# A change to a kernel

A Trainium2 kernel in Tile for eight cores. Each change is traced through the code before it is run; then its result is given, and at the end why.

## The inputs

From the reference program:

~~~python
kernel_name = 'mk_sandwich_d1_jaxref_r4_64e541'
~~~

The reference program's inputs, by name, type and shape, before any split over the cores:

~~~text
L0_attn_x: bfloat16 [2, 2048, 256]
L0_attn_Wq: bfloat16 [256, 256]
L0_attn_Wk: bfloat16 [256, 256]
L0_attn_Wv: bfloat16 [256, 256]
L0_attn_Wo: bfloat16 [256, 256]
L0_attn_q_norm_w: bfloat16 [16]
L0_attn_k_norm_w: bfloat16 [16]
L0_ffn_w1_w: bfloat16 [1024, 256]
L0_ffn_w1_s: bfloat16 [1024]
L0_ffn_w2_w: bfloat16 [1024, 256]
L0_ffn_w2_s: bfloat16 [1024]
L0_ffn_h1_w: bfloat16 [1024, 1024]
L0_ffn_h1_s: bfloat16 [1024]
L0_ffn_h2_w: bfloat16 [1024, 1024]
L0_ffn_h2_s: bfloat16 [1024]
L0_ffn_w3_w: bfloat16 [256, 1024]
L0_ffn_w3_s: bfloat16 [256]
~~~

## The kernel

This version passes the check below.

~~~python
import contextlib
import functools
import numpy as np
import ml_dtypes
import concourse.bass as bass
import concourse.tile as tile
from concourse import mybir
from concourse.libnrt import (
    TRN2_NUM_CORES_PER_NODE,
    PhysicalAddress,
    get_dma_mask_from_physical,
    logical_to_physical_core_id,
)
from concourse.kernels.custom_comms.subchip_allgather import CoreProgram, Write, plan as quad_plan
ACT = mybir.ActivationFunctionType
ALU = mybir.AluOpType
F32 = mybir.dt.float32
BF16 = mybir.dt.bfloat16
T, D, H, HD = 2048, 256, 16, 16
NCH = 4
WCUT = (1536, 1280)
HID = 1024
ALL8 = ("core_a", "core_b", "hbm")
GROUPS = [list(range(8))]
def input_shard_spec():
    return {
        "L0_attn_x": ("core_a", None, None),
        "L0_ffn_w1_w": (ALL8, None),
        "L0_ffn_w1_s": (ALL8,),
        "L0_ffn_w2_w": (ALL8, None),
        "L0_ffn_w2_s": (ALL8,),
        "L0_ffn_h1_w": (ALL8, None),
        "L0_ffn_h1_s": (ALL8,),
        "L0_ffn_h2_w": (ALL8, None),
        "L0_ffn_h2_s": (ALL8,),
        "L0_ffn_w3_w": (None, ALL8),
    }
@functools.cache
def chip_plan():
    node = TRN2_NUM_CORES_PER_NODE
    phys = [logical_to_physical_core_id(lg, 0, trn_type="TRN2") for lg in range(node)]
    progs = {}
    for lg, ps in enumerate(phys):
        first = lg - lg % 8
        masks = [(pd, get_dma_mask_from_physical(ps, pd)) for pd in phys[first : first + 8]]
        taken, writes = 0, {}
        for pd, mask in sorted(masks, key=lambda m: bin(m[1]).count("1")):
            mine = [e for e in range(16) if (mask & ~taken) >> e & 1][:2]
            assert len(mine) == 2
            engines = sum(1 << e for e in mine)
            taken |= engines
            writes[pd] = Write(pd, engines)
        progs[ps] = CoreProgram(ps, lg % 8, tuple(writes[pd] for pd, _ in masks))
    return tuple(progs[ph] for ph in range(node))
def _tables():
    inv = 1.0 / 10000.0 ** (np.arange(0, HD, 2, dtype=np.float32) / HD)
    fr = np.outer(np.arange(T, dtype=np.float32), inv).astype(np.float32)
    c, s = np.cos(fr), np.sin(fr)
    cos = np.concatenate([c, c], 1)
    sin = np.concatenate([-s, s], 1)
    cs = np.stack([cos, sin], 1)
    cs = cs.reshape(4, 4, 4, 32, 2, HD).transpose(2, 1, 3, 0, 4, 5)
    cs = cs.reshape(4, 128, NCH * 2 * HD)
    key = np.arange(128)[None, None, :]
    q = np.arange(32)[None, :, None] + 32 * np.arange(4)[:, None, None]
    m = np.where(key > q, -30000.0, 0.0)
    m = np.tile(m[:, None], (1, 4, 1, 1)).reshape(4, 128, 128)
    ident = np.eye(128)
    rep = np.tile(np.eye(32)[None, :, None, :], (4, 1, 4, 1)).reshape(128, 128)
    per_core = np.concatenate([cs, m], 2)
    rows = np.stack([cos, sin], 1).reshape(16, 128, 2 * HD).transpose(1, 0, 2).reshape(128, 512)
    return (
        per_core.astype(np.float32).astype(ml_dtypes.bfloat16),
        np.concatenate([ident, rep], 1).astype(ml_dtypes.bfloat16),
        rows.astype(np.float32).astype(ml_dtypes.bfloat16),
    )
def kernel(tc, ins, outs):
    nc = tc.nc
    x = ins["L0_attn_x"]
    out = outs[0]
    pc_np, id_np, rt_np = _tables()
    pc_dram = nc.inline_tensor(pc_np, name="per_core_tables")
    id_dram = nc.inline_tensor(id_np, name="ident_tables")
    rt_dram = nc.inline_tensor(rt_np, name="row_tables")
    ET = mybir.EngineType
    I32 = mybir.dt.int32
    pid = nc.sync.partition_id()
    r = nc.sync.snap(pid % 4)
    with tc.sbuf_pool(name="const", bufs=1) as const, tc.sbuf_pool(name="work", bufs=2) as work:
        nc.scalar.preload_act_table_set("natural_log_exp_and_others")
        nw = const.tile([128, 2, HD], BF16, name="nw")
        for n, w in enumerate(("q", "k")):
            nc.gpsimd.dma_start(
                out=nw[:, n, :], in_=ins[f"L0_attn_{w}_norm_w"][:].partition_broadcast(128)
            )
        xt = const.tile([128, NCH, D], BF16, name="xt")
        xv = x[0, :, :].rearrange("(j i r t) d -> r j i t d", j=4, i=4, r=4, t=32)
        tabs = const.tile([128, 128 + 128], BF16, name="tabs")
        idt = const.tile([128, 256], BF16, name="idt")
        nc.scalar.dma_start(out=idt[:], in_=id_dram[:, :])
        wqkv = const.tile([128, 2, 768], BF16, name="wqkv")
        for n, w in enumerate(("Wq", "Wk", "Wv")):
            nc.scalar.dma_start(
                out=wqkv[:, :, n * 256 : (n + 1) * 256],
                in_=ins["L0_attn_" + w][:, :].rearrange("(k p) o -> p k o", p=128),
            )
        for j in range(NCH):
            nc.sync.dma_start(
                out=xt[:, j, :],
                in_=xv[bass.ds(r, 1), j].rearrange("a i t d -> (a i) t d"),
            )
            if j == 0:
                nc.sync.dma_start(
                    out=tabs[:], in_=pc_dram[bass.ds(r, 1), :, :].rearrange("a p f -> (a p) f")
                )
        wo = const.tile([128, 2, 256], BF16, name="wo")
        wn = const.tile([128, 2816], BF16, name="wn")
        sc = const.tile([128, 6], BF16, name="sc")
        nc.sync.dma_start(out=wn[:, 0:256], in_=ins["L0_ffn_w1_w"][:, :])
        nc.sync.dma_start(out=wn[:, 256:512], in_=ins["L0_ffn_w2_w"][:, :])
        nc.sync.dma_start(out=wn[:, 512:1536], in_=ins["L0_ffn_h1_w"][:, :])
        nc.sync.dma_start(out=wn[:, 1536:2560], in_=ins["L0_ffn_h2_w"][:, :])
        nc.sync.dma_start(
            out=wn[:, 2560:2816].rearrange("p (k o) -> p k o", k=2),
            in_=ins["L0_ffn_w3_w"][:, :].rearrange("(k p) o -> p k o", p=128),
        )
        nc.sync.dma_start(out=wo[:], in_=ins["L0_attn_Wo"][:, :].rearrange("(k p) o -> p k o", p=128))
        for n, s in enumerate(("w1", "w2", "h1", "h2")):
            nc.gpsimd.dma_start(out=sc[:, n : n + 1], in_=ins[f"L0_ffn_{s}_s"][:].unsqueeze(1))
        nc.gpsimd.dma_start(out=sc[:, 4:6], in_=ins["L0_ffn_w3_s"][:].rearrange("(k p) -> p k", p=128))
        ident = idt[:, 0:128]
        irep = idt[:, 128:256].rearrange("p (g t) -> p g t", g=4)
        cs = tabs[:, 0:128].rearrange("p (j c d) -> p j c d", j=4, c=2)
        mk = tabs[:, 128:256]
        kr = [const.tile([128, 4, 4, 128], BF16, name=f"kr{j}") for j in range(NCH)]
        kt = [const.tile([128, 4, 4, 4, 32], BF16, name=f"kt{j}") for j in range(NCH)]
        vt = [const.tile([128, 4, H * 17], BF16, name=f"vt{j}") for j in range(NCH)]
        qt = const.tile([128, NCH, 4, 128], BF16, name="qt")
        snd = [const.tile([128, 512 + H * 17], BF16, name=f"snd{j}") for j in range(NCH)]
        qk = [const.tile([128, 2, H, 32], BF16, name=f"qk{j}") for j in range(NCH)]
        rope = const.tile([128, NCH, 2, 2, HD], BF16, name="rope")
        nws = const.tile([128, 2, HD], BF16, name="nws")
        wall = [const.tile([128, 8, n], BF16, name=f"wall{k}") for k, n in enumerate(WCUT)]
        wsnd = [const.tile([128, n], BF16, name=f"wsnd{k}") for k, n in enumerate(WCUT)]
        negm = const.tile([128, NCH, H], BF16, name="negm")
        x1 = const.tile([128, NCH, D], F32, name="x1")
        ao = const.tile([128, NCH, D], BF16, name="ao")
        yo = const.tile([128, NCH, D], BF16, name="yo")
        eps6 = const.tile([128, 1], F32, name="eps6")
        eps5 = const.tile([128, 1], F32, name="eps5")
        nc.vector.memset(eps6[:], 1e-6)
        nc.vector.memset(eps5[:], 1e-5)
        nc.vector.memset(negm[:], 0.0)
        for j in range(NCH):
            nc.vector.memset(kr[j][:], 0.0)
        for j in range(NCH):
            nc.gpsimd.memset(qk[j][:, :, :, 16:32], 0.0)
            nc.gpsimd.memset(qk[j][:, 1, :, 16:17], 1.0)
            nc.gpsimd.memset(snd[j][:, 512:].rearrange("p (h e) -> p h e", e=17)[:, :, 16:17], 1.0)
        flag = const.tile([128, 1], I32, name="flag")
        def norm_weights():
            nw2 = work.tile([128, 2, HD], F32, name="nw2")
            nmx = work.tile([128, 2], F32, name="nmx")
            nc.vector.tensor_mul(nw2[:], nw[:], nw[:])
            nc.vector.tensor_reduce(nmx[:], nw2[:], mybir.AxisListType.X, ALU.max)
            nc.vector.tensor_scalar(flag[:], nmx[:, 0:1], nmx[:, 1:2], 225.0, ALU.mult, ALU.is_gt)
            nc.vector.tensor_copy(nws[:, :, 0:8], nw[:, :, 8:16])
            nc.vector.tensor_copy(nws[:, :, 8:16], nw[:, :, 0:8])
            rope_tables(rope[:], cs, NCH)
        def rope_tables(dst, tab, rows):
            for c, w in enumerate((nw, nws)):
                nc.vector.tensor_mul(
                    dst[:, :, c],
                    tab[:, :, c, :].unsqueeze(2).to_broadcast([128, rows, 2, HD]),
                    w[:].unsqueeze(1).to_broadcast([128, rows, 2, HD]),
                )
        def rstd_of(dst, var, eps, scale=1.0):
            nc.scalar.activation(dst, var, ACT.Ln, bias=eps[:], scale=scale)
            nc.scalar.activation(dst, dst, ACT.Exp, scale=-0.5)
        def rstd_dve(var, n, scale, eps, tag):
            c = 0.703952253
            sv = 1.0 / (0.5 * c**3) ** 2
            v = work.tile([128, n], F32, name=f"v_{tag}")
            y = work.tile([128, n], F32, name=f"y_{tag}")
            a = work.tile([128, n], F32, name=f"a_{tag}")
            nc.vector.tensor_scalar(v[:], var, sv * scale, sv * eps, ALU.mult, ALU.add)
            nc.vector.tensor_scalar(
                y[:].bitcast(I32), v[:].bitcast(I32), -0.5, float(0x5F1FFFF9), ALU.mult, ALU.add
            )
            for k in (2.38924456, 3.0 / c**2):
                if n == 1:
                    nc.vector.scalar_tensor_tensor(a[:], y[:], v[:], y[:], ALU.mult, ALU.mult)
                else:
                    nc.vector.tensor_mul(a[:], y[:], y[:])
                    nc.vector.tensor_mul(a[:], a[:], v[:])
                nc.vector.scalar_tensor_tensor(y[:], a[:], k, y[:], ALU.subtract, ALU.mult)
            return y
        def ln(dst, src, tag, act=False):
            st = work.tile([128, 6], F32, name=f"st_{tag}")
            mv = work.tile([128, 2], F32, name=f"mv_{tag}")
            nc.vector.bn_stats(st[:], src)
            nc.vector.bn_aggr(mv[:], st[:])
            if act:
                y = work.tile([128, 1], F32, name=f"rs_{tag}")
                rstd_of(y[:], mv[:, 1:2], eps5)
            else:
                y = rstd_dve(mv[:, 1:2], 1, 1.0, 1e-5, tag)
            nc.vector.tensor_scalar(dst, src, mv[:, 0:1], y[:], ALU.subtract, ALU.mult)
        def head_rstd(uqk, act):
            u = uqk[:].rearrange("p n h d -> p (n h) d")
            sq = work.tile([128, 2 * H, HD], BF16, name="sq")
            if act:
                nc.scalar.activation(sq[:], u, ACT.Square)
            else:
                nc.vector.tensor_mul(sq[:], u, u)
            ss = work.tile([128, 2 * H], F32, name="ss")
            nc.vector.tensor_reduce(ss[:], sq[:], mybir.AxisListType.X, ALU.add)
            if act:
                rs = work.tile([128, 2 * H], F32, name="rsqk")
                rstd_of(rs[:], ss[:], eps6, scale=1.0 / HD)
            else:
                rs = rstd_dve(ss[:], 2 * H, 1.0 / HD, 1e-6, "qk")
            return rs
        def norm_rope(dst, uqk, rs, rp):
            u = uqk[:].rearrange("p n h d -> p (n h) d")
            un = work.tile([128, 2, H, HD], BF16, name="un")
            nc.vector.tensor_tensor(
                un[:].rearrange("p n h d -> p (n h) d"),
                u,
                rs[:].unsqueeze(2).to_broadcast([128, 2 * H, HD]),
                ALU.mult,
            )
            t1 = work.tile([128, 2, H, HD], BF16, name="t1")
            t2 = work.tile([128, 2, H, HD], BF16, name="t2")
            nc.vector.tensor_mul(t1[:], un[:], rp[:, 0].unsqueeze(2).to_broadcast([128, 2, H, HD]))
            for hf in range(2):
                o = slice(hf * 8, hf * 8 + 8)
                i = slice(8 - hf * 8, 16 - hf * 8)
                nc.vector.tensor_mul(
                    t2[:, :, :, o],
                    un[:, :, :, i],
                    rp[:, 1, :, o].unsqueeze(2).to_broadcast([128, 2, H, 8]),
                )
            nc.vector.tensor_add(dst[:, :, :, 0:16], t1[:], t2[:])
        def heads_transposed(tq, src):
            for g in range(4):
                nc.tensor.transpose(
                    tq[:, g, :], src[:, 4 * g : 4 * g + 4, :].rearrange("p h d -> p (h d)"), ident
                )
        qp = quad_plan(4, 0)
        xp = chip_plan()
        cc_kv, w_inc = {}, {}
        def to_dst(w, ap, sem):
            pa = PhysicalAddress.from_phys(w.dst)
            return bass.Dst(ap, rid=pa.rid, pnc=pa.pnc, write_sem=sem.sem)
        def send_kv(cc, chunks):
            for arm in tc.SwitchCoreId([ET.Pool], n=128):
                me = qp[arm.pa.phys]
                o = me.rank
                for n in chunks:
                    trs = []
                    for w in me.writes:
                        dst = lambda ap: to_dst(w, ap, cc.sems[n])
                        pieces = [
                            (
                                [snd[n][32 * hh : 32 * hh + 17, 0:512]],
                                [dst(kr[n][32 * hh : 32 * hh + 17, o, :, :].rearrange("p g t -> p (g t)"))],
                            )
                            for hh in range(4)
                        ]
                        for i in range(4):
                            pieces.append(
                                ([snd[n][32 * i : 32 * i + 32, 512:]], [dst(vt[n][32 * o : 32 * o + 32, i, :])])
                            )
                        trs.append(bass.RemoteDMATransfer(dma_engine_mask=w.engines, pieces=pieces))
                    cc.remote_dma_fused(trs)
        def send_w(cc, k):
            w_inc[k] = cc.remote_dma_broadcast_einops(
                wall[k][:], wsnd[k][:], remote_sem=cc.sems[NCH + k], repeat="R p f -> S p R f"
            )
        def wait_kv(cc, j):
            cc.wait_inc(cc.sems[j], 16, acquire=[kr[j][:], vt[j][:]])
            for g in range(4):
                nc.vector.tensor_copy(
                    kt[j][:, g].rearrange("p i o t -> p o i t"),
                    kr[j][:, :, g, :].rearrange("p o (i t) -> p o i t", i=4),
                )
        def wait_w(cc, k):
            cc.wait_inc(cc.sems[NCH + k], w_inc[k], acquire=[wall[k][:]])
        every = [const.tile([128, 2, 4, D], BF16, name=f"every{j}") for j in range(NCH)]
        def gather(j):
            with tc.collective(replica_groups=GROUPS, shared_outs=[every[j][:]], sems=1, stream=f"o{j}") as cc:
                for arm in tc.SwitchCoreId([ET.Pool], n=128):
                    me = xp[arm.pa.phys]
                    b, o = me.rank // 4, me.rank % 4
                    trs = []
                    for rank, w in enumerate(me.writes):
                        pa = PhysicalAddress.from_phys(w.dst)
                        dst = lambda ap: bass.Dst(ap, rid=pa.rid, pnc=pa.pnc, write_sem=cc.sems[0].sem)
                        if rank == 0:
                            pieces = [
                                (
                                    [yo[32 * i : 32 * i + 32, j, :]],
                                    [dst(every[j][32 * o : 32 * o + 32, b, i, :])],
                                )
                                for i in range(4)
                            ]
                        else:
                            pieces = [([yo[32 * o : 32 * o + 2, j, 0:16]], [dst(every[j][32 * o : 32 * o + 2, b, 0, 0:16])])]
                        trs.append(bass.RemoteDMATransfer(dma_engine_mask=w.engines, pieces=pieces))
                    cc.remote_dma_fused(trs)
                cc.wait_inc(cc.sems[0], 16, acquire=[every[j][:]])
            for b in range(2):
                (nc.scalar if b and j == 3 else nc.sync).dma_start(
                    out=out[b, :, :].rearrange("(j i p) d -> j p i d", j=4, i=4)[j], in_=every[j][:, b]
                )
        def row_maxima():
            unsafe = nc.values_load(
                flag[0:1, 0:1],
                engines=[ET.SP, ET.PE, ET.Activation, ET.DVE],
                min_val=0,
                max_val=1,
            )
            with (
                tc.sbuf_pool(name="mx", bufs=1) as mp,
                tc.If(unsafe > 0),
            ):
                rt = mp.tile([128, 16, 2, HD], BF16, name="rt")
                rr = mp.tile([128, 16, 2, 2, HD], BF16, name="rr")
                nc.sync.dma_start(out=rt[:].rearrange("p n c d -> p (n c d)"), in_=rt_dram[:, :])
                rope_tables(rr[:], rt[:], 16)
                ka = mp.tile([128, 4, T], BF16, name="ka")
                qa = mp.tile([128, NCH, 4, 128], BF16, name="qa")
                buf = mp.tile([128, 2, H, 32], BF16, name="buf")
                nc.vector.memset(buf[:], 0.0)
                cm = mp.tile([128, 4, 128], F32, name="cm")
                nc.vector.memset(cm[:], 0.0)
                for i in range(4):
                    rows = slice(32 * i, 32 * i + 32)
                    nc.vector.tensor_copy(cm[rows, i, :], mk[rows, :])
                    if i < 3:
                        nc.vector.memset(cm[rows, i + 1 :, :], -30000.0)
                for n in range(16 + NCH):
                    if n < 16:
                        xs = mp.tile([128, D], BF16, name="xs")
                        nc.sync.dma_start(out=xs[:], in_=x[0, 128 * n : 128 * n + 128, :])
                        src, rp = xs[:], rr[:, n]
                    else:
                        src, rp = xt[:, n - 16, :], rope[:, n - 16]
                    xm = mp.tile([128, D], BF16, name="xm")
                    ln(xm[:], src, "x", True)
                    tp = ft([128, 2, 128], BF16)
                    for k in range(2):
                        nc.tensor.transpose(tp[:, k, :], xm[:, k * 128 : (k + 1) * 128], ident)
                    xmt = mp.tile([128, 2, 128], BF16, name="xmt")
                    nc.vector.tensor_copy(xmt[:], tp[:])
                    uqk = ft([128, 2, H, HD], F32)
                    for k in range(2):
                        nc.tensor.matmul(uqk[:], xmt[:, k, :], wqkv[:, k, 0:512], start=k == 0, stop=k == 1)
                    norm_rope(buf, uqk, head_rstd(uqk, True), rp)
                    tq = st([128, 4, 128], BF16)
                    heads_transposed(tq, buf[:, 1 if n < 16 else 0])
                    if n < 16:
                        nc.vector.tensor_copy(ka[:, :, 128 * n : 128 * n + 128], tq[:])
                    else:
                        nc.vector.tensor_copy(qa[:, n - 16], tq[:])
                for j in range(NCH):
                    for h in range(H):
                        g, rows = h // 4, slice(32 * (h % 4), 32 * (h % 4) + 32)
                        mj = mp.tile([128, NCH], F32, name="mj")
                        for kj in range(j + 1):
                            sm = st([128, 512], F32)
                            nc.tensor.matmul(
                                sm[:], qa[rows, j, g, :], ka[rows, g, 512 * kj : 512 * kj + 512], start=True, stop=True
                            )
                            if kj == j:
                                md = mp.tile([128, 512], F32, name="md")
                                nc.vector.tensor_add(md[:], sm[:], cm[:].rearrange("p i t -> p (i t)"))
                            nc.vector.tensor_reduce(
                                mj[:, kj : kj + 1], (md if kj == j else sm)[:], mybir.AxisListType.X, ALU.max
                            )
                        m1 = mp.tile([128, 1], F32, name="m1")
                        nc.vector.tensor_reduce(m1[:], mj[:, 0 : j + 1], mybir.AxisListType.X, ALU.max)
                        nc.vector.tensor_scalar(negm[:, j, h : h + 1], m1[:], -1.0, None, ALU.mult)
        def project_v(j, xnt, pf, copy):
            uv = pf([128, H, HD], F32)
            for k in range(2):
                nc.tensor.matmul(uv[:], xnt[:, k, :], wqkv[:, k, 512:768], start=k == 0, stop=k == 1)
            copy(snd[j][:, 512:].rearrange("p (h e) -> p h e", e=17)[:, :, 0:16], uv[:])
        def project_qk(xnt, pf):
            uqk = pf([128, 2, H, HD], F32)
            for k in range(2):
                nc.tensor.matmul(uqk[:], xnt[:, k, :], wqkv[:, k, 0:512], start=k == 0, stop=k == 1)
            return uqk
        def normed(j, act):
            xn = work.tile([128, D], BF16, name="xn")
            ln(xn[:], xt[:, j, :], "x", act)
            return xn
        def x_transposed(xn, copy):
            tp = ft([128, 2, 128], BF16)
            for k in range(2):
                nc.tensor.transpose(tp[:, k, :], xn[:, k * 128 : (k + 1) * 128], ident)
            xnt = work.tile([128, 2, 128], BF16, name="xnt")
            copy(xnt[:], tp[:])
            return xnt
        def keys(j, pq):
            tk = pq([128, 4, 128], BF16)
            heads_transposed(tk, qk[j][:, 1])
            nc.vector.tensor_copy(snd[j][:, 0:512], tk[:].rearrange("p g t -> p (g t)"))
        def qkv(j):
            xn = normed(j, False)
            yield "lag", 3.0
            xnt = x_transposed(xn, nc.vector.tensor_copy)
            yield "pe", 0.2, 0.9
            yield "lag", 0.9
            project_v(j, xnt, ft, nc.vector.tensor_copy)
            yield "pe", 0.3, 0.9
            up = project_qk(xnt, ft)
            uqk = const.tile([128, 2, H, HD], F32, name="uqk")
            nc.vector.tensor_copy(uqk[:], up[:])
            norm_rope(qk[j], uqk, head_rstd(uqk, False), rope[:, j])
            yield "pe", 0.6, 1.2
            yield "lag", 6.0
            keys(j, ft)
            yield "pe", 0.3, 0.9
        def queries(j, pq):
            nc.vector.tensor_copy(qk[j][:, 0, :, 16], negm[:, j, :])
            tq = pq([128, 4, 128], BF16)
            heads_transposed(tq, qk[j][:, 0])
            nc.vector.tensor_copy(qt[:, j], tq[:])
        with (
            tc.psum_pool(name="ps_s", bufs=3) as pss,
            tc.psum_pool(name="ps_o", bufs=1) as pso,
            tc.psum_pool(name="ps_f", bufs=1) as psf,
            contextlib.ExitStack() as stack,
        ):
            ft = lambda shape, dt: psf.tile(shape, dt, name="f")
            ot = lambda shape, dt: pso.tile(shape, dt, name="o_ps")
            st = lambda shape, dt: pss.tile(shape, dt, name="s_ps")
            inbound = contextlib.ExitStack()
            cc_done = inbound.close
            cc_kv[0] = inbound.enter_context(
                tc.collective(
                    replica_groups=GROUPS,
                    shared_outs=[a[:] for a in kr + vt + wall],
                    sems=NCH + len(WCUT),
                    stream="in",
                )
            )
            cc = cc_kv[0]
            with tc.manual_schedule(engines={ET.Pool, ET.DVE, ET.Activation}):
                for n, (a, b) in enumerate(
                    ((0, 256), (256, 512), (512, 1536), (1536, 2560), (2560, 2688), (2688, 2816))
                ):
                    nc.gpsimd.tensor_scalar(
                        wn[:, a:b], wn[:, a:b], sc[:, n : n + 1], 0.5 if n == 1 else 1.0, ALU.mult, ALU.mult
                    )
                for j in range(NCH):
                    nc.gpsimd.memset(every[j][:], 0.0)
                def prepare(k):
                    lo = sum(WCUT[:k])
                    for b in range(0, WCUT[k] // 128, 8):
                        m = min(8, WCUT[k] // 128 - b)
                        tw = st([128, m, 128], BF16)
                        for q in range(m):
                            c = lo + 128 * (b + q)
                            nc.tensor.transpose(tw[:, q, :], wn[:, c : c + 128], ident)
                        nc.scalar.copy(
                            wsnd[k][:, 128 * b : 128 * (b + m)], tw[:].rearrange("p a b -> p (a b)")
                        )
                copy = nc.scalar.copy
                xn0 = normed(0, True)
                norm_weights()
                xnt0 = x_transposed(xn0, copy)
                xn1 = normed(1, True)
                u0 = project_qk(xnt0, st)
                rs0 = head_rstd(u0, True)
                xnt1 = x_transposed(xn1, copy)
                project_v(0, xnt0, ot, copy)
                norm_rope(qk[0], u0, rs0, rope[:, 0])
                u1 = project_qk(xnt1, st)
                rs1 = head_rstd(u1, True)
                keys(0, st)
                prepare(0)
                project_v(1, xnt1, ot, copy)
                norm_rope(qk[1], u1, rs1, rope[:, 1])
                keys(1, st)
                prepare(1)
                send_kv(cc, (0, 1))
                for k in range(2):
                    send_w(cc, k)
            row_maxima()
            fp = stack.enter_context(tc.sbuf_pool(name="ffn", bufs=2))
            gp = stack.enter_context(tc.sbuf_pool(name="glu", bufs=1))
            ptp = stack.enter_context(tc.sbuf_pool(name="pt", bufs=3))
            order = tc.manual_schedule(engines={ET.PE, ET.Activation, ET.Pool})
            order.__enter__()
            wait_kv(cc, 0)
            queries(0, st)
            wait_kv(cc, 1)
            queries(1, st)
            wait_w(cc, 0)
            def late_chunk(j):
                yield from qkv(j)
                send_kv(cc, (j,))
                queries(j, ft)
                yield "pe", 0.3, 0.9
                yield "lag", 7.5
                if j == 2:
                    wait_w(cc, 1)
                wait_kv(cc, j)
                if j == 3:
                    cc_done()
            acts, bank = {}, [ft]
            def scores(j, kb, pt):
                kj, ki = kb // 4, kb % 4
                lo = 32 * ki if kj == j else 0
                nq = 128 - lo
                sp = [pss.tile([128, 2, 512], F32, name="s_ps") for _ in range(2)]
                for g in range(4):
                    for hh in range(4):
                        rows = slice(32 * hh, 32 * hh + 32)
                        nc.tensor.matmul(
                            sp[hh // 2][:, hh % 2, g * nq : (g + 1) * nq],
                            kt[kj][rows, g, ki, :, :].rearrange("p o t -> p (o t)"),
                            qt[rows, j, g, lo:128],
                            start=g == 0,
                            stop=kj != j and g == 3,
                        )
                if kj == j:
                    for hh in range(4):
                        rows = slice(32 * hh, 32 * hh + 32)
                        nc.tensor.matmul(
                            sp[hh // 2][:, hh % 2, 0 : 4 * nq].rearrange("p (g q) -> p g q", g=4)[:, :, 0:32],
                            mk[rows, :],
                            irep[rows],
                            start=False,
                            stop=True,
                        )
                for u in range(2):
                    nc.scalar.activation(
                        pt[:, 2 * u : 2 * u + 2, :, lo:128],
                        sp[u][:, :, 0 : 4 * nq].rearrange("p b (g q) -> p b g q", g=4),
                        ACT.Exp,
                        scale=0.25,
                    )
            def values(j, kb, pt, o_ps):
                kj, ki = kb // 4, kb % 4
                last = kb == 4 * j + 3
                for hh in range(4):
                    for g in range(4):
                        h = 4 * g + hh
                        nc.tensor.matmul(
                            o_ps[:, h, :],
                            pt[:, hh, g, :],
                            vt[kj][:, ki, h * 17 : h * 17 + 17],
                            start=kb == 0 and h == 0,
                            stop=last and h == 15,
                        )
                if last:
                    rl = work.tile([128, H], F32, name="rl")
                    nc.vector.reciprocal(rl[:], o_ps[:, :, 16])
                    nc.vector.tensor_tensor(
                        ao[:, j, :].rearrange("p (h d) -> p h d", d=HD),
                        o_ps[:, :, 0:16],
                        rl[:].unsqueeze(2).to_broadcast([128, H, HD]),
                        ALU.mult,
                    )
            def transposed(src, name):
                tp = ft([128, 2, 128], BF16)
                for k in range(2):
                    nc.tensor.transpose(tp[:, k, :], src[:, k * 128 : (k + 1) * 128], ident)
                dst = work.tile([128, 2, 128], BF16, name=name)
                nc.vector.tensor_copy(dst[:], tp[:])
                return dst
            def project(j):
                yield "lag", 1.3
                aot = transposed(ao[:, j, :], "aot")
                yield "pe", 0.2, 0.9
                yield "lag", 0.9
                wo_ps = ft([128, D], F32)
                for k in range(2):
                    nc.tensor.matmul(wo_ps[:], aot[:, k, :], wo[:, k, :], start=k == 0, stop=k == 1)
                ws = work.tile([128, D], F32, name="ws")
                nc.vector.tensor_copy(ws[:], wo_ps[:])
                yl = work.tile([128, D], F32, name="yl")
                ln(yl[:], ws[:], "wo")
                nc.vector.tensor_add(x1[:, j, :], yl[:], xt[:, j, :])
                xn = work.tile([128, D], BF16, name="xn2")
                ln(xn[:], x1[:, j, :], "x1")
                yield "pe", 0.3, 0.9
                yield "lag", 6.5
                acts["x", j] = transposed(xn[:], "xnt2")
                yield "pe", 0.2, 0.9
                yield "lag", 0.9
            def glu(j):
                xnt = acts["x", j]
                a1 = fp.tile([128, 8, 128], BF16, name="a1")
                for hf in range(2):
                    for n in range(2):
                        p = bank[0]([128, 4, 128], F32)
                        for o in range(4):
                            for k in range(2):
                                nc.tensor.matmul(
                                    p[:, o, :],
                                    wall[0][:, 4 * hf + o, n * 256 + k * 128 : n * 256 + k * 128 + 128],
                                    xnt[:, k, :],
                                    start=k == 0,
                                    stop=k == 1,
                                )
                        if n == 0:
                            h1 = gp.tile([128, 4, 128], F32, name="h1")
                            nc.vector.tensor_copy(h1[:], p[:])
                            th = gp.tile([128, 4, 128], F32, name="th")
                            nc.scalar.activation(th[:], h1[:], ACT.Tanh, scale=0.5)
                            sl = gp.tile([128, 4, 128], F32, name="sl")
                            nc.vector.scalar_tensor_tensor(sl[:], th[:], 1.0, h1[:], ALU.add, ALU.mult)
                            yield "pe", 0.53, 1.2
                            yield "lag", 2.0
                        else:
                            nc.vector.tensor_mul(a1[:, 4 * hf : 4 * hf + 4, :], sl[:], p[:])
                            yield "pe", 0.53, 1.4
                yield "lag", 1.4
                acts["a1", j] = a1
            def hidden(j, layer):
                src = acts[f"a{layer + 1}", j]
                if j < 3:
                    pre = fp.tile([128, 8, 128], F32, name="pre")
                else:
                    dst = fp.tile([128, 8, 128], BF16, name=f"a{layer + 2}")
                for hf in range(2):
                    p = bank[0]([128, 4, 128], F32)
                    for o in range(4):
                        for k in range(8):
                            base = 128 * k + 512 * (1 - layer)
                            nc.tensor.matmul(
                                p[:, o, :],
                                wall[layer][:, 4 * hf + o, base : base + 128],
                                src[:, k, :],
                                start=k == 0,
                                stop=k == 7,
                            )
                        if o < 3:
                            yield "hold", 0.53, 0
                    if j < 3:
                        nc.vector.tensor_copy(pre[:, 4 * hf : 4 * hf + 4, :], p[:])
                    else:
                        nc.scalar.activation(dst[:, 4 * hf : 4 * hf + 4, :], p[:], ACT.Gelu)
                    yield "pe", 0.53, 1.2
                if j < 3:
                    acts["pre", j] = pre
                    yield "lag", 1.2
                    yield "gelu", layer
                else:
                    acts[f"a{layer + 2}", j] = dst
                    yield "lag", 0.8
            def gelu(j, layer):
                dst = fp.tile([128, 8, 128], BF16, name=f"a{layer + 2}")
                nc.scalar.activation(dst[:], acts["pre", j][:], ACT.Gelu)
                acts[f"a{layer + 2}", j] = dst
            def down(j):
                a3 = acts["a3", j]
                f_ps = ft([128, D], F32)
                for k in range(8):
                    nc.tensor.matmul(f_ps[:], a3[:, k, :], wall[1][:, k, 1024:1280], start=k == 0, stop=k == 7)
                fs = work.tile([128, D], F32, name="ws")
                nc.vector.tensor_copy(fs[:], f_ps[:])
                yl = work.tile([128, D], F32, name="yl")
                ln(yl[:], fs[:], "f")
                nc.vector.tensor_add(yo[:, j, :], yl[:], x1[:, j, :])
                yield "pe", 1.1, 0.9
                gather(j)
            def row_chunk(j):
                yield from project(j)
                yield from glu(j)
                yield from hidden(j, 0)
                yield from hidden(j, 1)
                yield from down(j)
            class Filler:
                def __init__(self):
                    self.t = 0.0
                    self.tasks = []
                    self.held = None
                    self.behind = 2.0
                    self.room = 0.0
                    self.single, self.free = True, 0.0
                def add(self, j):
                    self.tasks.append([j, row_chunk(j), self.t, None, 0.0])
                def step(self):
                    if self.held is None and self.t < self.free:
                        return None
                    for task in [self.held] if self.held else list(self.tasks):
                        while task[3] is None and task[2] <= self.t:
                            what, *arg = next(task[1], ("end",))
                            if what == "end":
                                self.tasks.remove(task)
                                break
                            if what == "lag":
                                task[2] = max(task[2], task[4] + arg[0])
                            elif what == "gelu":
                                task[3] = arg[0]
                            else:
                                self.held = task if what == "hold" else None
                                task[4] = self.t + arg[0]
                                if self.single:
                                    self.free = task[4] + arg[1]
                                return arg[0]
                    return None
                def fill(self, span, own):
                    start = self.t
                    self.room = min(self.room, 0.6) + span - own
                    while self.room > 0.25:
                        cost = self.step()
                        if cost is None:
                            break
                        self.room -= cost
                        self.t += cost
                    self.t = max(self.t + own, start + span)
                def require(self, key):
                    for task in list(self.tasks):
                        if task[0] == key:
                            for _ in task[1]:
                                pass
                            self.tasks.remove(task)
                def window(self):
                    did = [t for t in self.tasks if t[3] is not None]
                    for n, t in enumerate(did):
                        gelu(t[0], t[3])
                        t[2], t[3] = self.t + self.behind + 2.0 + n, None
                def finish(self):
                    while self.tasks:
                        cost = self.step()
                        if cost is not None:
                            self.t += cost
                        elif any(t[3] is not None for t in self.tasks):
                            self.window()
                        elif self.tasks:
                            self.t = min(t[2] for t in self.tasks)
            blocks = [(j, kb) for j in range(NCH) for kb in range(4 * (j + 1))]
            windows = {(2, 3), (3, 0), (3, 10)}
            fill = Filler()
            for j in (2, 3):
                fill.tasks.append([("send", j), late_chunk(j), 9.0 * (j - 2), None, 9.0 * (j - 2)])
            pts, o_tiles = {}, {}
            for n in range(len(blocks) + 1):
                span = 0.4
                if n < len(blocks):
                    j, kb = blocks[n]
                    if kb == 0 and j > 1:
                        fill.require(("send", j))
                    pt = pts[n] = ptp.tile([128, 4, 4, 128], BF16, name="pt")
                    lo = 32 * (kb % 4) if kb // 4 == j else 0
                    if lo:
                        nc.vector.memset(pt[:, :, :, 0:lo], 0.0)
                    scores(j, kb, pt)
                    span = 0.1 + 1.71 * (128 - lo) / 128
                    if (j, kb) in windows:
                        fill.window()
                        span += 3.5
                    fill.fill(span, 1.15)
                if n > 0:
                    pj, pkb = blocks[n - 1]
                    if pkb == 0:
                        o_tiles[pj] = pso.tile([128, H, 17], F32, name="o_ps")
                    values(pj, pkb, pts.pop(n - 1), o_tiles[pj])
                    if pkb == 4 * pj + 3:
                        fill.add(pj)
            fill.behind, fill.single, fill.free = 0.5, False, 0.0
            bank[0] = st
            fill.finish()
            order.__exit__(None, None, None)
~~~

## The check

Each version is built for the chip and then run in the instruction-level simulator with its race detector on. The run must end, and the outputs must be finite and agree with the reference within bounds. A version can fail by a data race, a semaphore race, a deadlock, NaN or inf, wrong values, a read of memory that it has not written, or a refusal by the build. The simulator fills memory that was never written with NaN and refuses most reads of bytes that still belong to an earlier tile. Tile gives a tile its slot at its first write; tiles of one tag take their slots in the order in which the code first writes them, while other ready work may be reordered; a deadlock over slots is found when the kernel is built.

## Change 1, to the kernel above

~~~diff
--- before.py
+++ after.py
@@ -493,7 +493,7 @@
             fp = stack.enter_context(tc.sbuf_pool(name="ffn", bufs=2))
             gp = stack.enter_context(tc.sbuf_pool(name="glu", bufs=1))
             ptp = stack.enter_context(tc.sbuf_pool(name="pt", bufs=3))
-            order = tc.manual_schedule(engines={ET.PE, ET.Activation, ET.Pool})
+            order = tc.manual_schedule(engines={ET.PE, ET.Activation, ET.Pool, ET.DVE})
             order.__enter__()
             wait_kv(cc, 0)
             queries(0, st)
@@ -595,6 +595,9 @@
                 yield "lag", 0.9
             def glu(j):
                 xnt = acts["x", j]
+                while acts.get("busy"):
+                    yield "wait", 0.3
+                acts["busy"] = True
                 a1 = fp.tile([128, 8, 128], BF16, name="a1")
                 for hf in range(2):
                     for n in range(2):
@@ -614,12 +617,13 @@
                             th = gp.tile([128, 4, 128], F32, name="th")
                             nc.scalar.activation(th[:], h1[:], ACT.Tanh, scale=0.5)
                             sl = gp.tile([128, 4, 128], F32, name="sl")
+                            yield "pe", 0.53, 1.2
+                            yield "lag", 2.2
+                        else:
                             nc.vector.scalar_tensor_tensor(sl[:], th[:], 1.0, h1[:], ALU.add, ALU.mult)
-                            yield "pe", 0.53, 1.2
-                            yield "lag", 2.0
-                        else:
                             nc.vector.tensor_mul(a1[:, 4 * hf : 4 * hf + 4, :], sl[:], p[:])
                             yield "pe", 0.53, 1.4
+                acts["busy"] = False
                 yield "lag", 1.4
                 acts["a1", j] = a1
             def hidden(j, layer):
@@ -695,7 +699,9 @@
                             if what == "end":
                                 self.tasks.remove(task)
                                 break
-                            if what == "lag":
+                            if what == "wait":
+                                task[2] = self.t + arg[0]
+                            elif what == "lag":
                                 task[2] = max(task[2], task[4] + arg[0])
                             elif what == "gelu":
                                 task[3] = arg[0]
~~~

### Trace

1. The hunks in order:
 - `order` now also fixes the order of DVE.
 - `glu` gains a lock, `acts["busy"]`, tested by `yield "wait", 0.3` and set before `a1`.
 - The `scalar_tensor_tensor` writing `sl` moves from the n=0 branch to the n=1 branch, and the lag goes from 2.0 to 2.2. Tags touched: `h1`, `th`, `sl` (one slot each) and bank `f` or `s_ps`.
 - The lock is dropped after the last "pe".
 - `step` handles "wait" by setting `task[2] = self.t + arg[0]`.
 No shape, semaphore count or pool size changes.

2. Is the moved instruction legal and fed? It reads `th` (written by `nc.scalar.activation(th[:], h1[:], ACT.Tanh...)`) and `h1`, Python locals of the n=0 trip of the same `hf`. It writes `sl`, which the next line reads together with `p`. Operands are SBUF for the first; the second has one PSUM input, as the Trainium skill's PSUM page permits (at most one). Same-engine read-after-write of `sl` needs a semaphore by the VectorE page; Tile tracks that dependency. Closed.

3. Can one-slot `h1`, `th`, `sl` cause a cycle now? `h1` stays live over a yield to the moved read. Another chunk's `h1` copy in that gap would sit earlier on DVE than the read that frees the slot: a deadlock. `while acts.get("busy")` bars every other `glu` there. Within one chunk, hf=1 writes `h1` after hf=0's n=1 trip has issued its read. Closed by the lock.

4. Can the lock spin for ever? "wait" puts `task[2]` past `self.t`, so the inner while leaves and the holder can go on. The holder meets only "pe" and "lag" until `acts["busy"] = False`; "gelu" and "hold" come later, in `hidden`. `finish` advances to the minimum `t[2]`. `require` drains only `("send", j)` tasks, which never enter `glu`. Closed.

5. Does the changed timing let `require` drain a late chunk while `hidden` holds bank `f`? By hand: n=0 ends at t=1.81, n=2 at 4.54, n=4 at 7.50 (chunk 0 added). At n=7 chunk 0 issues its first transposes. At n=12 (t=18.79) `require(("send", 2))` finds chunk 0 still in `project`, nothing held. Chunk 0 enters `glu` at n=19 (t=34.96); lag 2.2 ends at 37.69, and n=1 goes at n=21 (38.58). At n=24 (t=42.56) `require(("send", 3))` finds chunk 0 between its halves of `glu`; `held` is None and `f` has been read. Its first hold is at n=27. Closed.

6. Later trips: chunk 0's `hidden(0)` runs n=27 to 32, waits for gelu at n=33 and gets it at n=34 in window (3,10). Chunk 1 starts `glu` at n=34 (65.36). `finish` begins at 78.78 with chunk 0 midway in `hidden(1)`, chunk 1 after one `glu` piece, and chunks 2 and 3 fresh.

7. Two-slot tags in `finish`: can three `xnt2`, `xn2`, `a1` or `pre` be live? Chunk 1 finishes `glu` near 84.7. Chunks 2 and 3 issue `wo` near 83.1 and 83.4, then lag 6.5 holds their `transposed` to about 89.9 and 90.2, so only their two `xnt2` are live. `xn2` likewise has two. Chunk 2 takes the lock; chunk 3 waits. Chunk 1's `a1` is consumed by `hidden(0)`, first in the list, before chunk 3's `a1`. Chunk 0's last `pre` is read by the window near 82.4. No third tile.

8. DVE order elsewhere: `pt` memset at block n needs the slot of n-3, whose `values` was issued at trip n-2. `o_ps` is read at `last` before the next chunk's first `values`. `f` tiles are copied out before each ordinary yield; holds exclude other fill tasks. `uqk` is consumed before its yield. Every wait thus points back in program order.

9. Cross-core: DVE can stall at the `kt` copies in `wait_kv`. The matching `send_kv(cc, (j,))` precedes it in every core's order, and its inputs precede that. `cc_done()` runs by n=24, before `gather(0)`, which is reached in `finish`. No core's send comes after a wait that depends on it. The engine of `wait_inc` is not shown, but no ordering found turns on it.

10. Values: the same arithmetic on the same operands; only order moved. The riskiest access is the delayed read of one-slot `h1`, closed by `while acts.get("busy")`. No fault stands; the forecast is a pass, with the remaining doubt on a slot cycle under fixed DVE order.

Verdict before the run: it passes the check (chance of passing: 87 in 100).

### Result

The version passed the check.

## Why change 1 passed

A near version deadlocked:

~~~text
concourse.bass_interp.DeadlockException: Deadlock detected!
Tile h1_4980 (needed by I-4981, InstTensorCopy from kernel.py::613) is waiting for a slot of tag 'h1' (without tag= or offset=, a tile's tag is its name) of pool 'glu' (bufs=1); all of that tag's slots are held by h1_4965.
If the tiles on a line above must be live at the same time, raise bufs= for their tag or give some of them another tag.
Core 0, ins I-4983, InstActivation from kernel.py::615 deadlocked waiting for instruction I-4981, InstTensorCopy from kernel.py::613 to complete in instruction I-4983
[cut]
~~~

From that version to this one:

~~~diff
--- before.py
+++ after.py
@@ -596,4 +596,7 @@
             def glu(j):
                 xnt = acts["x", j]
+                while acts.get("busy"):
+                    yield "wait", 0.3
+                acts["busy"] = True
                 a1 = fp.tile([128, 8, 128], BF16, name="a1")
                 for hf in range(2):
@@ -621,4 +624,5 @@
                             nc.vector.tensor_mul(a1[:, 4 * hf : 4 * hf + 4, :], sl[:], p[:])
                             yield "pe", 0.53, 1.4
+                acts["busy"] = False
                 yield "lag", 1.4
                 acts["a1", j] = a1
@@ -696,5 +700,7 @@
                                 self.tasks.remove(task)
                                 break
-                            if what == "lag":
+                            if what == "wait":
+                                task[2] = self.t + arg[0]
+                            elif what == "lag":
                                 task[2] = max(task[2], task[4] + arg[0])
                             elif what == "gelu":
~~~

The weak place is the gap that the change opens inside `glu`. With DVE in `manual_schedule`, its instructions run in the order written. The `scalar_tensor_tensor` that reads `th` and `h1` now comes after the yield in the n == 0 branch, while pool `glu` has `bufs=1`. A second chunk's copy into `h1` written in that gap would precede on DVE the read that frees its slot.

`while acts.get("busy")`, with `acts["busy"] = True` before `a1` and `False` after the last "pe", keeps every other `glu` out of the gap. The holder's next `h1` copy is written only after its own read. "wait" moves `task[2]` past `self.t`, so the holder goes on.

The near version lacks these lines. Its message shows `h1_4980`, needed by copy I-4981, waiting for the slot held by `h1_4965`, and activation I-4983 waiting for I-4981. The message names no chunks. A recount makes the first clash likely between chunks 2 and 3 in `finish`: chunk 2's `h1` copy at t=91.425, chunk 3 ready at 91.625.

Before the change the read stood before the yield and DVE was not in the fixed order. The rule, from the message and the code: when one engine with a fixed order does both, a slot's last read must be written before the next first write that takes that slot (with `bufs=1`, the tag's very next one).

On a chip. No chip run of this version is shown, and a pass in the simulator leaves that open.

The trace in hindsight. The forecast was right, for the right cause. Step 3 decided it: it named the cycle on one-slot `h1` that the near version then showed, and the lock that bars it; step 4 closed the lock itself. The recount agrees: 18.79 at n=12, 34.96 at n=19, 42.56 at n=24, first hold at n=27, 65.36 at n=34, 78.78 at `finish`, then 84.7, 89.9 and 90.2. 

Step 9 left the engine of `wait_inc` open; by the tools' rule it executes nothing by default, and later accesses to the acquired buffers wait. The pass settles step 10's doubt about a slot cycle under fixed DVE order.

To carry over. When an engine's order becomes fixed and a read of a one-slot tile moves past a generator's yield, check whether another task can first-write that tag in the gap, and whether a lock covers everything from the first write to the last read and is always released.
